# A change to a kernel

A Trainium2 kernel in raw Bass. Each change is traced through the code before it is run; then its result is given, and at the end why.

## The inputs

The reference program's inputs, by name, type and shape:

~~~text
L0_attn_x: float32 [2, 1024, 128]
L0_attn_ln_l_g: float32 [128]
L0_attn_ln_l_b: float32 [128]
L0_attn_ln_g_g: float32 [128]
L0_attn_ln_g_b: float32 [128]
L0_attn_wl_in: float32 [384, 128]
L0_attn_bl_in: float32 [384]
L0_attn_wl_out: float32 [128, 128]
L0_attn_bl_out: float32 [128]
L0_attn_wg_in: float32 [384, 128]
L0_attn_bg_in: float32 [384]
L0_attn_wg_out: float32 [128, 128]
L0_attn_bg_out: float32 [128]
L0_ffn_index_b: int32 [256]
L0_ffn_index_t: int32 [256]
L0_ffn_sw1: float32 [64, 128]
L0_ffn_sb1: float32 [64]
L0_ffn_sw2: float32 [64, 128]
L0_ffn_sb2: float32 [64]
L0_ffn_sw3: float32 [128, 64]
L0_ffn_sb3: float32 [128]
L0_ffn_s_ln_g: float32 [64]
L0_ffn_s_ln_b: float32 [64]
L0_ffn_sg_w: float32 [1, 128]
L0_ffn_sg_b: float32 [1]
L0_ffn_eg_w: float32 [8, 128]
L0_ffn_eg_b: float32 [8]
L0_ffn_exp_bias: float32 [8]
L0_ffn_ew1: float32 [8, 64, 128]
L0_ffn_eb1: float32 [8, 64]
L0_ffn_ew2: float32 [8, 64, 128]
L0_ffn_eb2: float32 [8, 64]
L0_ffn_ew3: float32 [8, 128, 64]
L0_ffn_eb3: float32 [8, 128]
L0_ffn_sel_ln_g: float32 [64]
L0_ffn_sel_ln_b: float32 [64]
L1_attn_w_q: float32 [16, 64, 128]
L1_attn_w_k: float32 [16, 64, 128]
L1_attn_w_v: float32 [16, 64, 128]
L1_attn_w_o: float32 [128, 1024]
L1_ffn_gate_w: float32 [128, 8]
L1_ffn_w1: float32 [8, 128, 512]
L1_ffn_b1: float32 [8, 512]
L1_ffn_w2: float32 [8, 512, 128]
L1_ffn_b2: float32 [8, 128]
L2_attn_ln_w: float32 [2, 128]
L2_attn_ln_b: float32 [2, 128]
L2_attn_Wk: float32 [2, 128, 128]
L2_attn_Wv: float32 [2, 128, 128]
L2_attn_Wr: float32 [2, 128, 128]
L2_attn_Wo: float32 [2, 128, 128]
L2_ffn_wg1: float32 [128, 32]
L2_ffn_bg1: float32 [32]
L2_ffn_wg2: float32 [32, 8]
L2_ffn_w_in: float32 [8, 128, 256]
L2_ffn_w_out: float32 [8, 256, 128]
L3_attn_Wq: float32 [16, 128, 8]
L3_attn_Wk: float32 [16, 128, 8]
L3_attn_Wv: float32 [16, 128, 8]
L3_attn_gn_weight: float32 [128]
L3_attn_gn_bias: float32 [128]
L3_attn_Wout: float32 [128, 128]
L3_ffn_Wg: float32 [128, 8]
L3_ffn_W1: float32 [8, 128, 256]
L3_ffn_b1: float32 [8, 256]
L3_ffn_W2: float32 [8, 256, 128]
L3_ffn_b2: float32 [8, 128]
~~~

## The kernel

This version passes the check below. Parts that the changes do not touch are left out, as marked.

~~~python
from contextlib import ExitStack
import concourse.bass as bass
from concourse import mybir
F32 = mybir.dt.float32
I32 = mybir.dt.int32
BF16 = mybir.dt.bfloat16
ALU = mybir.AluOpType
ACT = mybir.ActivationFunctionType
AX = mybir.AxisListType
P = 128
D = 128
B = 2
T = 1024
NT = B * T // P
TB = T // P
GT = 4
NG = NT // GT
GW = GT * P
# ... lines 19 to 22 left out
        self.eng, self.sem, self.base, self.k, self.turn, self.per = eng, sem, 0, 0, None, 0
# ... lines 24 to 26 left out
        at = self.base + self.k
        self.eng.wait_ge(self.sem, at if self.turn is None else self.turn * self.per + at)
    def loop(self, turn, per, first=0):
# ... lines 30 to 33 left out
class Core:
# ... lines 35 to 40 left out
        self.ident = self.sb("ident", [P, P])
        self.stat = self.sb("stat", [P, NT, 6])
        self.small = self.sb("small", [P, 24, NT])
        self.ps = ctx.enter_context(nc.psum_tensor("ps", [P, 8, 512], F32))
# ... lines 45 to 56 left out
        self.zeros = self.sb("zeros", [P, GW], BF16)
        self.future = self.sb("future", [P, P], BF16)
    def sb(self, name, shape, dt=F32):
        return self.ctx.enter_context(self.nc.sbuf_tensor(name, shape, dt))
# ... lines 61 to 63 left out
        sem, start = self.shared[name]
# ... lines 65 to 68 left out
    def sem(self, name):
        return self.ctx.enter_context(self.nc.semaphore(name))
def carve(area, *shapes):
    at, out = 0, []
# ... lines 73 to 88 left out
    for _ in range(3):
# ... lines 90 to 95 left out
        ins = dve.bn_stats(stat[:, bass.ds(g * (GT * 6) + j * 6, 6)], x[:, bass.ds(g * GW + j * D, D)])
    k.stats_given = True
    return ins
def row_stats(dve, st, src, stat, n, width, sm, inner=False, given=False):
    if not given:
        for i in range(n):
            last = dve.bn_stats(stat[:, i, :], src[:, i, :])
# ... lines 103 to 124 left out
        self.sem, self.start = sem, start
# ... lines 126 to 133 left out
def norm_vector(dve, st, k, s, inner=False, src=None, dst=None):
    src = k.x if src is None else src
    dst = k.xn if dst is None else dst
# ... lines 137 to 139 left out
        ins = dve.tensor_scalar(dst[:, t, :], src[:, t, :], mean[:, t:t + 1], rstd[:, t:t + 1],
                                ALU.subtract, ALU.mult)
# ... lines 142 to 153 left out
def norm_scalar(act, k, s, scale=None, bias=None):
    for g in range(NG):
        act.wait_ge(s.turned.sem, s.turned.at(g + 1))
        dst, src = k.xnT[:, g * GW:(g + 1) * GW], k.ps[:, 6 + g % 2, :]
# ... lines 158 to 162 left out
def front_stats(dve, st, k, g0, g1, inner=False):
    lo, hi = g0 * GT, g1 * GT
    sm = k.small
    for t in range(lo, hi):
        ins = dve.bn_aggr(sm[:, 0:2, t], k.stat[:, t, :])
    st.done(ins)
    mean, var, v, rstd, t, w, r2, both = (sm[:, i, lo:hi] for i in range(8))
# ... lines 170 to 182 left out
        ins = dve.tensor_scalar(k.xn[:, t, :], k.x[:, t, :], mean, rstd, ALU.subtract, ALU.mult)
    ins.then_inc(norm.rows.sem, 1)
def front_turn(pe, k, norm, g, bank=6):
    pe.wait_ge(norm.rows.sem, norm.rows.at(g + 1))
    for j in range(GT):
        ins = pe.transpose(k.ps[:, bank, j * P:(j + 1) * P], k.xn[:, g * GT + j, :], k.ident[:, :])
    ins.then_inc(norm.turned.sem, 1)
def front_out(act, k, norm, g, bank=6, scale=None, bias=None):
    act.wait_ge(norm.turned.sem, norm.turned.at(g + 1))
    dst, src = k.xnT[:, g * GW:(g + 1) * GW], k.ps[:, bank, :]
    if scale is None:
        ins = act.activation(dst, src, ACT.Copy)
    else:
        ins = act.activation(dst, src, ACT.Identity, bias=bias, scale=scale)
# ... lines 197 to 236 left out
def moe_logits(pe, k, s, g0, g1):
# ... lines 238 to 242 left out
    for t in range(g0 * GT, g1 * GT):
        cols = slice(t * P, (t + 1) * P)
        lhs, rhs = (w.glowT[:, cols], w.wg2[:, :]) if s.gate == "gelu" else (k.xnT[:, cols], w.gate[:, :])
        ins = pe.matmul(k.ps[:, 6, t * NE:(t + 1) * NE], lhs, rhs, start=True, stop=True)
    ins.then_inc(s.logits.sem, 1)
def moe_top(dve, st, k, s, g0, g1, batch):
    lo, hi = g0 * GT, g1 * GT
# ... lines 250 to 264 left out
    ins = dve.tensor_tensor(R[:, 4], R[:, 0], wide(m1), ALU.subtract)
# ... lines 266 to 280 left out
def moe_tensor(pe, k, s):
    w, nf, S, nxt = s.w, s.nf, s.units, s.nxt
# ... lines 283 to 295 left out
    for n in range(NG * S):
# ... lines 297 to 303 left out
        for j in range(GT):
            ins = pe.matmul(k.ps[:, 2 + e % 4, j * P:(j + 1) * P], w.h[:, n % 2, j * P:(j + 1) * P],
                            w.w2[:, e, f, :], start=(f == 0 and j == 0), stop=(f == nf - 1),
                            skip_group_check=True)
# ... lines 308 to 335 left out
    w, nf, S, nxt = s.w, s.nf, s.units, s.nxt
# ... lines 337 to 365 left out
    w, nf, S, nxt = s.w, s.nf, s.units, s.nxt
# ... lines 367 to 399 left out
class Causal:
    HEADS, DH = 16, 64
# ... lines 402 to 413 left out
        self.scores = k.sem(f"{n}_scores")
        self.negmax = k.sem(f"{n}_negmax")
# ... lines 416 to 424 left out
        q, kT, v, self.pT, self.p, self.o, self.wb, self.den, self.rden, nm = carve(
            k.arena, (B, T), (B, T), (NT, P), (2, TB, GW), (4, T), (GW,), (3, P), (NT, 2), (NT, 2), (8,))
        self.q, self.kT, self.v = q, kT, v
        self.nm = nm.rearrange("p (u h i) -> p u h i", u=2, h=2)
# ... lines 429 to 448 left out
def causal_tensor(pe, k, s):
# ... lines 450 to 453 left out
        at = b * T + g * GW
# ... lines 455 to 462 left out
    def scores(f, b, u):
        if u == 0:
            pe.wait_ge(s.q_out, 2 * f + 1)
            pe.wait_ge(s.kv_out, 4 * f + 1)
        if u == s.FIRST:
            pe.wait_ge(s.q_out, 2 * f + 2)
            pe.wait_ge(s.kv_out, 4 * f + 2)
        for i, qt, _, width in s.spans(u):
            for c in range(0, width, GW):
                n = min(GW, width - c)
                for h in range(2):
                    rows = slice(64 * h, 64 * h + 64)
                    pe.matmul(k.ps[:, 2 * h + i + c // GW, 0:n], s.q[rows, b, qt * P:(qt + 1) * P],
                              s.kT[rows, b, c:c + n], start=True, stop=c + n < width,
                              tile_position=(64 * h, 0), skip_group_check=True)
        for h in range(2):
            for i, qt, _, width in s.spans(u):
                n = (width - 1) % GW + 1
                ins = pe.matmul(k.ps[:, 2 * h + i + (width - 1) // GW, n - P:n], k.ident_bf[:, :], k.future[:, :],
                                start=False, stop=True, skip_group_check=True)
            ins.then_inc(s.scores, 1)
    def turn(f, u, h, first):
        for i, (_, kt, m, at) in enumerate(s.quads(u)):
# ... lines 486 to 493 left out
    def values(f, b, qts, first=False):
        g = qts[0] // GT
        lo, hi = qts[0] % GT * P, (qts[-1] % GT + 1) * P
        unit = {3: s.FIRST, 5: s.FIRST + 2, 7: U}[qts[-1]]
        pe.wait_ge(s.probsT_a, 2 * (f * U) + 2 * unit)
        pe.wait_ge(s.probsT_v, 2 * (f * U) + 2 * unit)
        if not first:
            pe.wait_ge(s.y_used, f * 4 + 2 * g)
        pe.wait_ge(s.kv_out, f * 4 + (3 + g))
        for kt in range(qts[-1] + 1):
            at = max(lo, (kt - g * GT) * P)
            for h in range(2):
                ins = pe.matmul(k.ps[64 * h:64 * h + 64, 6, at:hi], s.v[:, b * TB + kt, 64 * h:64 * h + 64],
                                s.pT[:, h, kt, at:hi], start=(kt == 0), stop=(kt == qts[-1]),
                                tile_position=(0, 64 * h), skip_group_check=True)
                if kt == qts[-1] and qts[-1] % GT == GT - 1:
                    ins.then_inc(s.o_mm, 1)
# ... lines 511 to 520 left out
    def pair(p, first=False, last=False):
        for b in range(B):
            f, begin, end = p * B + b, first and b == 0, last and b == B - 1
# ... lines 524 to 567 left out
    for bank, (what, g) in enumerate((("q", 0), ("k", 0), ("q", 1), ("k", 1), ("v", 0), ("v", 1))):
# ... lines 569 to 574 left out
    pair(0, first=True)
# ... lines 576 to 580 left out
def causal_scalar(act, k, s):
# ... lines 582 to 586 left out
    def exp(f, b, u, first=False):
# ... lines 588 to 597 left out
        for i, (qt, a, m, _) in enumerate(s.quads(u)):
# ... lines 599 to 608 left out
    def pair(p, first=False, last=False):
        for b in range(B):
            f, begin, end = p * B + b, first and b == 0, last and b == B - 1
# ... lines 612 to 631 left out
    pair(0, first=True)
# ... lines 633 to 636 left out
def causal_vector(dve, st, k, s):
# ... lines 638 to 646 left out
    def negmax(f, u):
# ... lines 648 to 654 left out
        for i, (qt, a, m, _) in enumerate(s.quads(u)):
# ... lines 656 to 670 left out
    def pair(p, first=False, last=False):
        for b in range(B):
            f, begin, end = p * B + b, first and b == 0, last and b == B - 1
# ... lines 674 to 687 left out
    for bank, what, g in ((3, "k", 0), (5, "k", 1), (6, "v", 0), (7, "v", 1)):
# ... lines 689 to 692 left out
    pair(0, first=True)
# ... lines 694 to 702 left out
        ins = token_stats(dve, k, g)
# ... lines 704 to 718 left out
        _, self.h, self.kk, self.r, self.states, self.prod, self.decay = carve(
            k.arena, (k.moe_floats,), (NT, D), (NT * P,), (NT * P,), (NT * P,), (NT * P,), (T,))
# ... lines 721 to 751 left out
def mix_scalar(act, k, s):
    w = s.w
    act.wait_ge(w.loaded, w.loads)
    for i in range(s.LAYERS):
        if i:
            norm_scalar(act, k, s.norms[i], scale=w.ln[:, 0, i:i + 1], bias=w.ln[:, 1, i:i + 1])
        for g in range(NG):
# ... lines 759 to 763 left out
            cols = slice(g * GW, (g + 1) * GW)
            act.activation(s.r[:, cols], k.ps[:, 3 * (g % 2) + 2, :], ACT.Sigmoid)
            act.activation(s.kk[:, cols], k.ps[:, 3 * (g % 2), :], ACT.Copy).then_inc(s.k_out, 1)
def mix_vector(dve, st, k, s):
# ... lines 768 to 771 left out
    for i in range(s.LAYERS):
        if i:
            norm_vector(dve, st, k, s.norms[i], src=s.h)
        for g in range(NG):
            n = i * NG + g
            dve.wait_ge(s.k_out, n + 1)
            cols = slice(g * GW, (g + 1) * GW)
            dve.scalar_tensor_tensor(s.kk[:, cols], s.kk[:, cols], 1.0 - s.DECAY, k.ps[:, 3 * (g % 2) + 1, :],
                                     ALU.mult, ALU.mult).then_inc(s.kv, 1)
            if g % (NG // B) == NG // B - 1:
                b = g // (NG // B)
                cols = slice(b * T, (b + 1) * T)
# ... lines 784 to 788 left out
                dve.tensor_tensor(s.prod[:, cols], s.states[:, cols], s.r[:, cols], ALU.mult).then_inc(s.y, 1)
# ... lines 790 to 799 left out
        ins = token_stats(dve, k, g)
    st.done(ins)
    k.stats_given = False
class Retention:
    DH = 8
    CHUNKS = NT // B
    def __init__(self, k, n, w):
# ... lines 807 to 816 left out
        self.scores = k.sem(f"{n}_scores")
# ... lines 818 to 822 left out
        self.sums = k.sem(f"{n}_sums")
# ... lines 824 to 827 left out
        (self.qm, self.kT, self.qd, self.v, self.kd, self.oT, self.vm, self.S, self.KV, self.gr, self.gs) = carve(
            k.arena, (4, NT * P), (NT * P,), (NT * P,), (NT, P), (NT, P), (NT * P,), (2, 544), (P,), (P,),
            (NG * 6,), (10, B))
        self.pT = [v.rearrange("p t d -> p (t d)").rearrange("p (h l) -> p h l", l=P) for v in (k.acc, k.xn)]
    def half(self, i):
# ... lines 833 to 835 left out
def retention_pool(pool, k, s):
    pool.wait_ge(s.free.sem, s.free.at(NG * NE))
    pool.memset(s.vm[:, :, :], 0.0).then_inc(s.cleared, 1)
def retention_tensor(pe, k, s):
    w = s.w
    pe.wait_ge(w.loaded, w.loads)
    pe.wait_ge(s.free.sem, s.free.at(NG * NE))
    for g in range(NG):
        bank, cols = 4 * (g % 2), slice(g * GW, (g + 1) * GW)
# ... lines 845 to 850 left out
        pe.matmul(k.ps[:, bank, :], w.wq[:, :], k.xnT[:, cols], start=True, stop=True).then_inc(s.q_mm, 1)
        if g >= 2:
            pe.wait_ge(s.k_out, g - 1)
        pe.matmul(k.ps[:, bank + 1, :], w.wk[:, :], k.xnT[:, cols], start=True, stop=True).then_inc(s.k_mm, 1)
        if g >= 2:
            pe.wait_ge(s.kv_out, 2 * (g - 1))
        for at, rhs in ((bank + 2, w.wk), (bank + 3, w.wv)):
# ... lines 858 to 862 left out
    def scores(n):
        pe.wait_ge(s.masked, 4 * (n // GT + 1))
        for half in range(2):
            i = 2 * n + half
            if i == 0:
                pe.wait_ge(s.kv_out, 2 * NG)
            if i >= 3:
                pe.wait_ge(s.decayed, i - 2)
            for j in range(2):
                rows = slice(64 * half + 32 * j, 64 * half + 32 * j + 32)
                pe.matmul(k.ps[:, 2 * (i % 3) + j, :], s.kT[rows, n * P:(n + 1) * P],
                          s.qm[rows, :, n * P:(n + 1) * P], start=True, stop=True,
                          tile_position=(rows.start, 0)).then_inc(s.scores, 1)
# ... lines 876 to 883 stand in the diff
            pe.wait_ge(s.state, s.updates(n))
            pe.matmul(k.ps[:, 6, 0:P], s.S, s.qd[:, n * P:(n + 1) * P], start=True, stop=False,
# ... lines 886 to 891 stand in the diff
            for q in range(4):
                ins = pe.matmul(k.ps[32 * q:32 * q + 32, 6, 0:P],
                                s.vm[:, n % 2, P * m + 32 * q:P * m + 32 * q + 32], s.pT[n % 2][:, 4 * q + m, :],
                                start=(c == 0 and m == 0), stop=(m == 3), tile_position=(0, 32 * q),
                                skip_group_check=True)
                if m == 3:
                    ins.then_inc(s.o_mm, 1)
    for i in range(2):
        pe.wait_ge(s.sums, i + 1)
# ... lines 901 to 909 left out
def retention_scalar(act, k, s):
# ... lines 911 to 919 left out
    def spread(n):
# ... lines 921 to 924 left out
        dst = s.vm[:, n % 2, :].rearrange("p (m x) -> p m x", x=P + 8)[:, :, 0:P]
        act.activation(dst.rearrange("p m (q z) -> p m q z", z=32)[:, :, :, 0:8],
                       s.v[:, n, :].rearrange("p (q m d) -> p m q d", m=4, d=8), ACT.Copy).then_inc(s.vm_out, 1)
    spread(0)
    spread(1)
    for n in range(NT):
        act.wait_ge(s.o_mm, 4 * (n + 1))
        act.activation(s.oT[:, n * P:(n + 1) * P], k.ps[:, 6, 0:P], ACT.Copy).then_inc(s.o_out, 1)
        if n + 2 < NT:
            spread(n + 2)
def retention_vector(dve, st, k, s):
# ... lines 936 to 941 left out
    for g in range(NG):
        bank, cols = 4 * (g % 2), slice(g * GW, (g + 1) * GW)
# ... lines 944 to 956 left out
        dve.tensor_copy(s.v[:, g * GT:(g + 1) * GT, :], tiles(k.ps[:, bank + 3, :])).then_inc(s.kv_out, 1)
# ... lines 958 to 960 left out
    for n in range(NT):
        c = n % s.CHUNKS
        for half in range(2):
            i = 2 * n + half
            dve.wait_ge(s.scores, 2 * i + 2)
# ... lines 966 to 970 left out
        if c < s.CHUNKS - 1:
            dve.wait_ge(s.outer, s.updates(n) + 1)
            if c == 0:
                dve.tensor_tensor(s.S, k.ps[:, 7, 0:P], w.block[:, :], ALU.mult).then_inc(s.state, 1)
# ... lines 975 to 987 left out
    dve.tensor_scalar(mean, dm, 0.25, None, ALU.mult).then_inc(s.sums, 1)
    dve.tensor_reduce(G[:, 6, :], parts[:, :, :, 2], AX.X, ALU.add)
    dve.wait_ge(s.sums, 1)
# ... lines 991 to 999 left out
    dve.tensor_tensor(var, G[:, 6, :], dm, ALU.add).then_inc(s.sums, 1)
# ... lines 1001 to 1015 left out
        ins = token_stats(dve, k, g)
# ... lines 1017 to 1050 left out
        ins = pe.matmul(k.ps[0:NE, 1, 0:D], w.bsel[:, q, :], w.ew3[:, q, :], start=(q == 0), stop=(q == NE // 2 - 1))
# ... lines 1052 to 1097 left out
        ins = pe.matmul(k.ps[:, 4, 0:s.M], k.xn[:, t, :], s.hot[:, t, :], start=(t == 0), stop=(t == NT - 1))
# ... lines 1099 to 1106 left out
        ins = pe.matmul(k.ps[:, 5, m * 9:m * 9 + 9], s.xmT[:, m * P:(m + 1) * P], w.score[:, :],
                        start=True, stop=True)
# ... lines 1109 to 1131 left out
        ins = pe.transpose(k.ps[0:NE, 4, m * P:(m + 1) * P], s.rt[:, 8 + m, 0:NE], k.ident[:, :])
# ... lines 1133 to 1139 left out
        ins = pe.matmul(k.ps[:, 5, m * P:(m + 1) * P], s.cT[0:NE, m * P:(m + 1) * P], w.B3[:, :],
                        start=False, stop=True)
# ... lines 1142 to 1152 left out
def l0moe_scalar(act, k, s):
# ... lines 1154 to 1157 left out
    act.activation(s.xmT, k.ps[:, 4, 0:s.M], ACT.Copy).then_inc(s.xm.sem, 1)
# ... lines 1159 to 1162 left out
    for q in range(2):
        act.wait_ge(s.zT_ps.sem, s.zT_ps.at(q + 1))
        act.activation(s.zTs[:, q * 512:(q + 1) * 512], k.ps[:, 6 + q, :], ACT.Copy).then_inc(s.zT.sem, 1)
# ... lines 1166 to 1169 left out
    for q in range(2):
        act.wait_ge(s.zT_ps.sem, s.zT_ps.at(q + 3))
        act.activation(s.zTs[:, q * 512:(q + 1) * 512], k.ps[:, 6 + q, :], ACT.Copy).then_inc(s.zT.sem, 1)
    act.wait_ge(s.zT_ps.sem, s.zT_ps.at(5))
    act.activation(s.cT[0:NE, :], k.ps[0:NE, 4, 0:s.M], ACT.Copy).then_inc(s.zT.sem, 1)
def l0moe_vector(dve, st, k, s):
# ... lines 1176 to 1203 left out
    def by_e(row, lo=0, n=NE):
# ... lines 1205 to 1227 left out
        ins = dve.tensor_tensor(z, z, R[:, 8 + m, 0:NE].unsqueeze(2).broadcast_to([P, NE, s.H]), ALU.mult)
# ... lines 1229 to 1231 left out
        for odd in range(2):
# ... lines 1233 to 1239 left out
    cols = k.ps[:, :, :].rearrange("p a (b c) -> p a b c", c=256)
    for half in range(2):
# ... lines 1242 to 1245 left out
        dve.wait_ge(s.scattered.sem, s.scattered.at(half + 1))
# ... lines 1247 to 1261 left out
        for g in range(half * (NG // 2), (half + 1) * (NG // 2)):
            ins = token_stats(dve, k, g)
        st.done(ins)
class Full:
    HEADS, DH = 16, 8
# ... lines 1267 to 1276 stand in the diff
        self.qk_mm = k.sem(f"{n}_qk_mm")
        self.q_out = k.sem(f"{n}_q_out")
# ... lines 1279 to 1285 left out
        self.stacked = [k.sem(f"{n}_stacked{i}") for i in range(self.SLOTS)]
        self.vg = k.sem(f"{n}_vg")
        self.biased_q = k.sem(f"{n}_biased_q")
        self.ring_full = k.sem(f"{n}_ring_full")
        self.ring_free = k.sem(f"{n}_ring_free")
        self.negmax = k.sem(f"{n}_negmax")
        self.max_parts = k.sem(f"{n}_max_parts")
        self.scores = k.sem(f"{n}_scores")
        self.probs = k.sem(f"{n}_probs")
# ... lines 1295 to 1301 stand in the diff
        self.fT_mm = k.sem(f"{n}_fT_mm")
        self.fT = k.sem(f"{n}_fT")
        self.y_mm = k.sem(f"{n}_y_mm")
        self.y_used = k.sem(f"{n}_y_used")
        self.biased = k.sem(f"{n}_biased")
# ... lines 1307 to 1313 stand in the diff
        self.r32 = k.acc.rearrange("p t d -> p (t d)")
        self.split = parts.bitcast(BF16).rearrange("p (s i n) -> p s i n", s=2, i=3)
        self.acc = k.acc
        self.dram = [k.nc.dram_tensor(f"{n}_parts_{c}", [3, P, NT * P], BF16, kind="Internal").ap() for c in "qk"]
        self.fTs = self.q32
        self.xl, self.qkv, self.olT, self.ind, vs, self.o = carve(
# ... lines 1320 to 1333 stand in the diff
            sp.wait_ge(s.parts, 2 * b + c + 1)
            sp.dma_start(s.dram[c][:, :, b * T:(b + 1) * T].rearrange("i p n -> p i n"),
                         s.split[:, c, :, b * T:(b + 1) * T]).then_inc(s.stored[b], 16)
    def load(slot, head, b):
        sp.dma_start(s.stack[s.MAX_ROW:s.MAX_ROW + 3, slot, 0, :], s.stack[s.MAX_ROW + 3:s.MAX_ROW + 6, slot, 0, :])\
            .then_inc(s.stacked[slot], 16)
        for i in range(3):
            rows = s.stack[3 * i * s.DH:3 * (i + 1) * s.DH, slot, :, :]
            channels = s.dram[0][i, bass.ds(head * s.DH, s.DH), b * T:(b + 1) * T]
            sp.dma_start(rows[:, 0, :], channels.unsqueeze(0).broadcast_to([3, s.DH, T])).then_inc(s.stacked[slot], 16)
            sp.dma_start(rows[:, 1, :], s.dram[1][:, bass.ds(head * s.DH, s.DH), b * T:(b + 1) * T])\
                .then_inc(s.stacked[slot], 16)
    def max_rows(n, slot):
        sp.wait_ge(s.max_parts, n + 1)
        for i in range(3):
            sp.dma_start(s.stack[s.MAX_ROW + i:s.MAX_ROW + i + 1, slot, 0, :], s.nmT[0:TB, slot % 2, i, :])\
                .then_inc(s.stacked[slot], 16)
    def turn(t, last=False):
        for q in range(s.SLOTS):
            if not (last and q == s.SLOTS - 1):
                max_rows(t * s.SLOTS + (q + 1), (q + 1) % s.SLOTS)
            if not last:
                sp.wait_ge(s.scores, t * (s.SLOTS * TB) + (q + 1) * TB)
# ... lines 1357 to 1369 left out
def full_pool(pool, k, s):
# ... lines 1371 to 1375 left out
    pool.memset(s.stack[64:P, :, :, :], 0.0).then_inc(s.biased, 1)
    pool.wait_ge(s.biased, 2)
    pool.memset(s.stack[s.MAX_ROW:s.MAX_ROW + 3, :, 1, :], 1.0).then_inc(s.zeroed, 1)
# ... lines 1379 to 1384 left out
    def fixed_values(n, head, b, place, first):
        if not first:
            pool.wait_ge(s.values, (n - 1) * (TB // 2))
# ... lines 1388 to 1390 left out
    def max_parts(n, number, place):
        a, b, c = (s.nmT[0:TB, place, i, :] for i in range(3))
        full, r, zero = s.nmf[0:TB, :], s.nmr[0:TB, :], k.zeros[0:TB, 0:P]
        pool.wait_ge(s.ring_free, number + 1)
        own.done(pool.tensor_tensor(a, full, zero, ALU.add))
        own.done(pool.tensor_tensor(r, full, a, ALU.subtract))
        own.done(pool.tensor_tensor(b, r, zero, ALU.add))
# ... lines 1398 to 1403 stand in the diff
        pool.wait_ge(s.normalized, n + 1)
    def turn(t, first=False, last=False):
        for q in range(s.SLOTS):
            n = t * s.SLOTS + q
            begin = first and q == 0
            fixed_values(n, t * (s.SLOTS // B) + q // B, q % B, q % 2, first=first and q < 2)
            if not (last and q == s.SLOTS - 1):
                if q == 0 and not first:
# ... lines 1412 to 1421 stand in the diff
        turn(t)
    own.end(s.TURNS - 1)
    turn(s.TURNS - 1, last=True)
    divide(s.PHASES - 1, s.HEADS - 1, B - 1)
def full_tensor(pe, k, s):
# ... lines 1427 to 1444 left out
    for c in range(3):
        ins = pe.matmul(k.ps[:, 4, 4 * c:4 * c + 4], w.wl[:, c, :], s.xl, start=True, stop=True)
    ins.then_inc(s.local_mm, 1)
    pe.wait_ge(s.local, 1)
    pe.matmul(k.ps[:, 5, 0:8], w.block[:, :], s.loc[:, 0, :], start=True, stop=True).then_inc(s.local_mm, 1)
# ... lines 1450 to 1469 stand in the diff
        if not (first and kt < 2):
            pe.wait_ge(s.probs, n * TB + (kt - 1))
        for h in range(s.QH):
            ins = pe.matmul(k.ps[:, 3 + 2 * (kt % 2) + h, :], s.stack[:, slot, 1, kt * P:(kt + 1) * P],
                            s.stack[:, slot, 0, h * GW:(h + 1) * GW], start=True, stop=True)
        ins.then_inc(s.scores, 1)
# ... lines 1476 to 1496 stand in the diff
            n = t * s.SLOTS + q
# ... lines 1498 to 1526 stand in the diff
    for g in range(NG):
        for j in range(GT):
            ins = pe.transpose(k.ps[:, g, j * P:(j + 1) * P], s.acc[:, g * GT + j, :], k.ident[:, :])
# ... lines 1530 to 1544 left out
def full_scalar(act, k, s):
    w = s.w
    act.wait_ge(w.loaded, w.loads)
    for g in range(NG):
# ... lines 1549 to 1555 left out
        act.activation(k.xnT[:, g * GW:(g + 1) * GW], k.ps[:, 6 + g % 2, :], ACT.Identity,
                       bias=w.cols[:, 1:2], scale=w.cols[:, 0:1]).then_inc(s.norm.ready.sem, 1)
# ... lines 1558 to 1566 left out
        ins = act.activation(s.qkv[:, c, :], k.ps[:, 4, 4 * c:4 * c + 4], ACT.Identity,
                             bias=(w.scaled[:, 1:2], w.cols[:, 8:9], w.cols[:, 9:10])[c],
                             scale=(s.DH ** -0.5, 1.0, 1.0)[c])
# ... lines 1570 to 1572 left out
    def o_copy(n, first=False):
        act.wait_ge(s.values, n * (TB // 2) + TB // 2)
# ... lines 1575 to 1580 stand in the diff
            begin = first and q == 0
# ... lines 1582 to 1587 stand in the diff
                bank = 3 + 2 * (kt % 2)
                act.activation(s.pT[:, kt, :], k.ps[:, bank:bank + 2, :].rearrange("p a b -> p (a b)"), ACT.Exp)\
                    .then_inc(s.probs, 1)
    turn(0, first=True)
# ... lines 1592 to 1597 stand in the diff
            .then_inc(s.fT, 1)
def full_vector(dve, st, k, s):
    w = s.w
    dve.wait_ge(w.loaded, w.loads)
    st.done(dve.tensor_scalar(w.scaled[:, 0:1], w.cols[:, 4:5], s.DH ** -0.5, None, ALU.mult))
    dve.tensor_scalar(w.scaled[:, 1:2], w.cols[:, 7:8], s.DH ** -0.5, None, ALU.mult).then_inc(s.biased_q, 1)
    norm_vector(dve, st, k, s.norm, inner=True)
    for b in range(B):
        for c in range(2):
            cols = slice(b * T, (b + 1) * T)
# ... lines 1608 to 1623 left out
    def by_query(c):
        return s.qkv[:, c, :].rearrange("p (b i) -> p b i", b=B).unsqueeze(3).broadcast_to([P, B, 2, 2])
    def by_key(c):
        return s.qkv[:, c, :].rearrange("p (b i) -> p b i", b=B).unsqueeze(2).broadcast_to([P, B, 2, 2])
    dve.tensor_tensor(bij(0), by_query(0), by_key(1), ALU.mult).then_inc(s.local, 1)
# ... lines 1629 to 1637 left out
    st.done(dve.reciprocal(tot, tot))
    st.done(dve.tensor_tensor(bij(6), bij(3), tot.unsqueeze(3).broadcast_to([P, B, 2, 2]), ALU.mult))
    st.done(dve.tensor_tensor(bij(6), bij(6), by_key(2), ALU.mult))
    st.done(dve.memset(s.olT[:, :, :], 0.0))
# ... lines 1642 to 1702 stand in the diff
        x = k.x[:, g * GT:(g + 1) * GT, :]
        dve.tensor_tensor(x, k.ps[:, 4 + g, :].rearrange("p (j d) -> p j d", d=D), x, ALU.add).then_inc(s.y_used, 1)
        dve.wait_ge(s.y_used, g + 1)
        ins = token_stats(dve, k, g)
    st.done(ins)
class Weights:
# ... lines 1709 to 1712 left out
    def load(self, eng, dst, src):
        eng.dma_start(dst, src).then_inc(self.loaded, 16)
# ... lines 1715 to 1733 left out
def build(nc, ins, out, plan):
    with ExitStack() as ctx:
# ... lines 1736 to 1751 left out
        F0.number, F0.numberc, F0.tokens = k.sb("l0_number", [P, 256]), k.sb("l0_numberc", [P, 2]), k.sb("l0_tokens", [P, NT])
        F0.sw3, F0.ew3, F0.sb_rows, F0.bsel, F0.bmask, F0.ln, F0.tmp, F0.tmpc, ib, it, ibc, itc = carve(
            k.arena, (D,), (4, D), (P,), (4, NE), (4, NE), (4,), (256,), (2,), (256,), (256,), (2,), (2,))
        F0.ib, F0.it, F0.ibc, F0.itc = (v.bitcast(I32) for v in (ib, it, ibc, itc))
# ... lines 1756 to 1761 stand in the diff
            last = stages[-1] if stages else None
            early = NG - 1 if last is not None and last[0] == "moe" else 0
# ... lines 1764 to 1781 left out
        for (kind, s), (_, nxt) in zip(stages, stages[1:]):
# ... lines 1783 to 1787 left out
        block = ctx.enter_context(nc.Block())
        def loads():
            for m, dst in (("sw12", F0.sw12), ("ew12", F0.ew12), ("score", F0.score), ("ew3", F0.ew3), ("B3", F0.B3),
                           ("ln", F0.ln), ("bmask", F0.bmask), ("tokens", F0.tokens), ("ibc", F0.ibc), ("itc", F0.itc)):
                yield F0, dst[:], ins[f"l0_{m}"]
            for half in range(2):
                yield F0, F0.sw3[64 * half:64 * half + 64, :], ins["l0_sw3"]
            for m, dst in (("ub", F0.ub), ("eb12", F0.eb12), ("score_b", F0.score_b), ("exp_b", F0.exp_b),
# ... lines 1796 to 1802 stand in the diff
            yield A2, A2.wo[:, :, :], ins["l2_wo"]
            yield A2, A2.ln[:, :, :], ins["l2_ln"]
            for m, dst in (("wq", A3.wq), ("wk", A3.wk), ("wv", A3.wv), ("wo", A3.wo), ("mask", A3.mask),
                           ("kinv", A3.kinv), ("qdec", A3.qdec), ("kdec", A3.kdec), ("block", A3.block),
# ... lines 1807 to 1824 left out
        for w, _, _ in todo + late:
            w.loads += 16
        @block.sync
        def _(sp):
            for g in range(NG):
                sp.dma_start(k.x[:, g * GT:(g + 1) * GT, :], tiles(ins["x"])[:, g * GT:(g + 1) * GT, :]).then_inc(k.x_in, 16)
            for w, dst, src in todo:
                sp.dma_start(dst, src).then_inc(w.loaded, 16)
# ... lines 1833 to 1839 left out
            for w, dst, src in late:
                sp.dma_start(dst, src).then_inc(w.loaded, 16)
# ... lines 1842 to 1847 left out
        def _(pool):
            pool.memset(k.ident[:, :], 0.0).then_inc(k.consts, 1)
# ... lines 1850 to 1854 left out
            pool.memset(k.zeros[:, :], 0.0).then_inc(k.consts, 1)
# ... lines 1856 to 1872 left out
        def _(pe):
# ... lines 1874 to 1890 left out
        def _(act):
# ... lines 1892 to 1905 left out
        def _(dve):
# ... lines 1907 to 1925 left out
def layout(a):
# ... lines 1927 to 1965 left out
        return np.concatenate([first, second], axis=-1)
# ... lines 1967 to 1982 left out
    for n, v in (("ib", a["L0_ffn_index_b"]), ("it", a["L0_ffn_index_t"])):
        out[f"l0_{n}"] = v[None]
        out[f"l0_{n}c"] = v.reshape(-1, P).T
    for n, w_in, w_out in (("wg", a["L0_attn_wg_in"], a["L0_attn_wg_out"]), ("wl", a["L0_attn_wl_in"], a["L0_attn_wl_out"])):
        out[f"l0a_{n}"] = np.concatenate([w_in, w_out]).reshape(4, D, D).transpose(2, 0, 1)
# ... lines 1988 to 1993 stand in the diff
    return out
PLAN = ("l0ffn", "l0attn", "l0ffn", "l1ffn", "l1attn", "l1ffn", "l2ffn", "l2attn", "l2ffn", "l3ffn", "l3attn", "l3ffn")
def kernel(**inputs):
    import numpy as np
# ... lines 1998 to 2000 left out
    arrays, ins = {}, {}
# ... lines 2002 to 2004 left out
        ins[name] = nc.dram_tensor(f"in_{name}", a.shape, mybir.dt.from_np(a.dtype), kind="ExternalInput").ap()
# ... lines 2006 to 2009 left out
~~~

## The check

Each version is built for the chip and then run in the instruction-level simulator with its race detector on. The run must end, and the outputs must be finite and agree with the reference within bounds. A version can fail by a data race, a semaphore race, a deadlock, NaN or inf, wrong values, a read of memory that it has not written, or a refusal by the build. The simulator fills memory that was never written with NaN and refuses most reads of bytes that still belong to an earlier tile. The race detector takes semaphore waits and drains, with what follows from them, as order. Queue order serves between TensorE's matmuls and transposes, except in the row-tile case below; on another engine it does not order a compute instruction's write after an earlier compute instruction's read, whatever the distance. It also counts as data races, when nothing orders them, two engines on one PSUM bank and 32-partition quadrant, reads included; two matmuls from different row tiles of one tiling mode into one bank and quadrant; and two Pool instructions in which different Q7 cores both read or both write the same 16 partitions, the cores being counted from each operand's start partition. A wait on an engine's compute instruction covers its earlier compute instructions. Most reads of SBUF or PSUM bytes last written under another tensor's name are refused, padding included.

## Change 1, to the kernel above

~~~diff
--- before.py
+++ after.py
@@ -876,8 +876,6 @@
     scores(0)
     for n in range(NT):
         c = n % s.CHUNKS
-        if n + 1 < NT:
-            scores(n + 1)
         if n >= 1:
             pe.wait_ge(s.o_out, n)
         if c:
@@ -886,6 +884,8 @@
                       skip_group_check=True)
         if c < s.CHUNKS - 1:
             pe.matmul(k.ps[:, 7, 0:P], s.kd[:, n, :], s.v[:, n, :], start=True, stop=True).then_inc(s.outer, 1)
+        if n + 1 < NT:
+            scores(n + 1)
         pe.wait_ge(s.vm_out, n + 1)
         pe.wait_ge(s.decayed, 2 * n + 2)
         for m in range(4):
@@ -1267,10 +1267,13 @@
     ROWS = 9 * DH
     MAX_ROW = 96
     QH = T // GW
-    RING, SLOTS, PHASES = 3, 4, HEADS * B
+    SLOTS, PHASES = 4, HEADS * B
     TURNS = PHASES // SLOTS
-    MAXIMA = TB * QH
-    STEP = MAXIMA + 1
+    TURNED = 3
+    GROUPS = [(0, 1), (1, 3), (3, 4), None, (4, 5), (5, 7), (7, 8), (8, 10), (10, 11), (11, 13), (13, 14), (14, 16)]
+    STEP = len(GROUPS)
+    GROUPS_AT = {(0, 0): 0, (0, 1): 1, (1, 0): 2, (2, 0): 4, (2, 1): 5, (3, 0): 6, (3, 1): 7, (4, 0): 8, (5, 0): 9,
+                 (6, 0): 10, (7, 1): 11}
     LOADS, MAX_LOADS = 2 * 3 + 1, 3
     def __init__(self, k, n, w):
         self.norm, self.w, self.n = Norm(k, n), w, n
@@ -1295,7 +1298,7 @@
         self.values = k.sem(f"{n}_values")
         self.o_out = k.sem(f"{n}_o_out")
         self.oT_mm = k.sem(f"{n}_oT_mm")
-        self.oT_used = k.sem(f"{n}_oT_used")
+        self.sums_out = k.sem(f"{n}_sums_out")
         self.divisor = k.sem(f"{n}_divisor")
         self.normalized = k.sem(f"{n}_normalized")
         self.pool_steps = k.sem(f"{n}_pool_steps")
@@ -1307,7 +1310,7 @@
         self.q32, self.k32, parts, stacks, self.loc, nm2, self.nm, self.sums, self.rsum, nmT, self.nmr, self.nmf = carve(
             k.arena, (NT * P,), (NT * P,), (2 * 3 * NT * P // 2,), (self.SLOTS * 2 * T // 2,), (20, 8),
             (2 * TB * self.QH,), (TB,), (TB, self.DH + 1), (TB,), (2 * 3 * P // 2,), (P,), (P,))
-        self.nm2 = nm2.rearrange("p (a t h) -> p a t h", a=2, h=self.QH)
+        self.nm2 = nm2.rearrange("p (a i) -> p a i", a=2)
         self.pT, = carve(k.arena, (TB, T))
         self.stack = stacks.bitcast(BF16).rearrange("p (s c n) -> p s c n", s=self.SLOTS, c=2)
         self.nmT = nmT.bitcast(BF16).rearrange("p (a i q) -> p a i q", a=2, i=3)
@@ -1320,14 +1323,14 @@
             k.xn.rearrange("p t d -> p (t d)"), (4,), (3, 4), (B, P), (P,), (2 * TB * (self.DH + 1),), (GW,))
         self.vs = vs.rearrange("p (a t e) -> p a t e", a=2, e=self.DH + 1)
         self.v = k.xnT.rearrange("p (t d) -> p t d", d=P)
-    def item(self, t, q, i, alone=False):
-        at = (4 if not alone else 0) if i is None else i + (i >= 4 and q != -2)
+    def group(self, t, q, j, alone=False):
         if t is None:
-            number = at + (self.MAXIMA if q == -1 else 0)
-            return number, number % self.RING, number - self.RING + 1
-        place = self.STEP * q + at
-        number = t * (self.STEP * self.SLOTS) + (self.MAXIMA + self.STEP + place)
-        return number, place % self.RING, number - (1 if place < 2 else self.RING - 1)
+            number = j - (q == -2 and j > self.TURNED) + (q == -1) * (self.STEP - 1)
+            return number, number - (0 if q == -2 and j == self.TURNED + 1 else 1)
+        number = 2 * self.STEP - 1 + (t * self.SLOTS + q) * self.STEP + (0 if alone else j)
+        return number, number - (0 if alone else 1)
+    def start(self, t, q):
+        return 2 * self.STEP - 1 + (t * self.SLOTS + q) * self.STEP
 def full_sync(sp, k, s):
     def store(b):
         for c in range(2):
@@ -1398,6 +1401,7 @@
         pool.tensor_tensor(c, r, b, ALU.subtract).then_inc(s.max_parts, 1)
         pool.wait_ge(s.max_parts, n + 1)
     def divide(n, head, b):
+        pool.wait_ge(s.sums_out, n + 1)
         pool.wait_ge(s.divisor, n + 1)
         pool.tensor_tensor(s.acc[:, b * TB:(b + 1) * TB, bass.ds(head * s.DH, s.DH)], s.sums[:, :, 0:s.DH],
                            s.rsum[:, :].unsqueeze(2).broadcast_to([P, TB, s.DH]), ALU.mult).then_inc(s.normalized, 1)
@@ -1412,10 +1416,10 @@
                     pool.wait_ge(s.stacked[s.SLOTS - 1], t * lap)
                 if q:
                     pool.wait_ge(s.stacked[q - 1], t * lap + lap)
-                max_parts(n + 1, s.item(t, q, None, last and q == s.SLOTS - 2)[0], (q + 1) % 2)
+                max_parts(n + 1, s.group(t, q, s.TURNED, last and q == s.SLOTS - 2)[0], (q + 1) % 2)
             if not begin:
                 divide(n - 1, t * (s.SLOTS // B) + (q - 1) // B, (q - 1) % B)
-    max_parts(0, s.item(None, -1, None)[0], 0)
+    max_parts(0, s.group(None, -1, s.TURNED)[0], 0)
     turn(0, first=True)
     with pool.Fori(1, s.TURNS - 1) as t:
         own.loop(t, s.SLOTS * 3, first=1)
@@ -1450,20 +1454,23 @@
     pe.wait_ge(s.v_out, NG)
     pe.wait_ge(s.local, 2)
     lap = 16 * (s.LOADS + s.MAX_LOADS)
-    def by_query(t, q, i, slot, laps):
-        _, bank, free = s.item(t, q, i)
-        qt, half = divmod(i, s.QH)
-        if i == 0:
+    def maxima(t, q, j, slot, laps):
+        _, free = s.group(t, q, j)
+        if j == 0:
             pe.wait_ge(s.stacked[slot], laps * lap + 16 * s.LOADS)
         if not (t is None and free <= 0):
             pe.wait_ge(s.ring_free, free)
-        pe.matmul(k.ps[:, bank, :], s.stack[:, slot, 0, qt * P:(qt + 1) * P],
-                  s.stack[:, slot, 1, half * GW:(half + 1) * GW], start=True, stop=True).then_inc(s.ring_full, 1)
+        lo, hi = s.GROUPS[j]
+        for i in range(lo, hi):
+            qt, half = divmod(i, s.QH)
+            ins = pe.matmul(k.ps[:, 2 if hi - lo == 1 else i - lo, :], s.stack[:, slot, 0, qt * P:(qt + 1) * P],
+                            s.stack[:, slot, 1, half * GW:(half + 1) * GW], start=True, stop=True)
+        ins.then_inc(s.ring_full, 1)
     def turn_max(t, q, n, alone=False):
-        _, bank, free = s.item(t, q, None, alone)
+        _, free = s.group(t, q, s.TURNED, alone)
         pe.wait_ge(s.negmax, n + 1)
         pe.wait_ge(s.ring_free, free)
-        pe.transpose(k.ps[0:TB, bank, 0:P], s.nm, k.ident[:, :]).then_inc(s.ring_full, 1)
+        pe.transpose(k.ps[0:TB, 0, 0:P], s.nm, k.ident[:, :]).then_inc(s.ring_full, 1)
     def by_key(n, kt, slot, laps, first):
         if kt == 0:
             pe.wait_ge(s.stacked[slot], laps * lap + lap)
@@ -1476,21 +1483,24 @@
     def values(n, m, place, first=False):
         if m == 0:
             pe.wait_ge(s.vg, n + 1)
-            if not first:
-                pe.wait_ge(s.oT_used, n)
-            pe.matmul(k.ps[:, 7, :], k.zeros[:, 0:P], k.zeros[:, :], start=True, stop=False, skip_group_check=True)
+            if first:
+                pe.matmul(k.ps[:, 7, :], k.zeros[:, 0:P], k.zeros[:, :], start=True, stop=True)
+            else:
+                pe.wait_ge(s.sums_out, n)
+                pe.wait_ge(s.divisor, n)
         pe.wait_ge(s.probs, n * TB + (2 * m + 2))
         for h in range(s.QH):
             for odd in range(2):
                 at = 32 * (2 * h + odd)
                 ins = pe.matmul(k.ps[at:at + s.DH + 1, 7, :], s.vs[:, place, 2 * m + odd, :],
-                                s.pT[:, 2 * m + odd, h * GW:(h + 1) * GW], start=False, stop=(m == TB // 2 - 1),
+                                s.pT[:, 2 * m + odd, h * GW:(h + 1) * GW], start=(m == 0), stop=(m == TB // 2 - 1),
                                 tile_position=(0, at), skip_group_check=True)
         ins.then_inc(s.values, 1)
     def by_token(n):
         pe.wait_ge(s.o_out, n + 1)
         for j in range(GT):
-            ins = pe.transpose(k.ps[:, 7, j * P:(j + 1) * P], s.o[:, j * P:(j + 1) * P], k.ident[:, :])
+            ins = pe.matmul(k.ps[:, 7, j * 18:(j + 1) * 18], s.o[:, j * P:(j + 1) * P], w.sel[:, :],
+                            start=True, stop=True)
         ins.then_inc(s.oT_mm, 1)
     def turn(t, first=False, last=False):
         for q in range(s.SLOTS):
@@ -1498,29 +1508,32 @@
             begin = first and q == 0
             more = not (last and q >= s.SLOTS - 2)
             for kt in range(TB):
-                if more:
-                    by_query(t, q, 2 * kt, (q + 2) % s.SLOTS, t + (1 if q >= 2 else 0))
-                by_key(n, kt, q, t, begin)
-                if more:
-                    by_query(t, q, 2 * kt + 1, (q + 2) % s.SLOTS, t + (1 if q >= 2 else 0))
+                for place in range(2):
+                    if more and (kt, place) in s.GROUPS_AT:
+                        maxima(t, q, s.GROUPS_AT[kt, place], (q + 2) % s.SLOTS, t + (1 if q >= 2 else 0))
+                    if place == 0:
+                        by_key(n, kt, q, t, begin)
                 if kt == 1 and not (last and q == s.SLOTS - 1):
                     turn_max(t, q, n + 1, alone=not more)
                 if kt == 1 and not begin:
+                    values(n - 1, 2, (q - 1) % 2)
                     values(n - 1, 3, (q - 1) % 2)
                 if kt == 2 and not begin:
                     by_token(n - 1)
-                if kt in (4, 6, 7):
-                    values(n, (4, 6, 7).index(kt), q % 2, first=begin)
-    for i in range(s.MAXIMA):
-        by_query(None, -2, i, 0, 0)
-    for i in range(s.MAXIMA):
-        by_query(None, -1, i, 1, 0)
-        if i == 3:
-            turn_max(None, -1, 0)
+                if kt == 6:
+                    values(n, 0, q % 2, first=begin)
+                    values(n, 1, q % 2)
+    for q in (-2, -1):
+        for j in range(s.STEP):
+            if j != s.TURNED:
+                maxima(None, q, j, q + 2, 0)
+            elif q == -1:
+                turn_max(None, q, 0)
     turn(0, first=True)
     with pe.Fori(1, s.TURNS - 1) as t:
         turn(t)
     turn(s.TURNS - 1, last=True)
+    values(s.PHASES - 1, 2, 1)
     values(s.PHASES - 1, 3, 1)
     by_token(s.PHASES - 1)
     pe.wait_ge(s.normalized, s.PHASES)
@@ -1575,6 +1588,13 @@
         if not first:
             act.wait_ge(s.oT_mm, n)
         act.activation(s.o, k.ps[:, 7, :], ACT.Copy).then_inc(s.o_out, 1)
+    def sums(n, first=False):
+        act.wait_ge(s.oT_mm, n + 1)
+        if not first:
+            act.wait_ge(s.normalized, n)
+        act.activation(s.sums[:, :, :].rearrange("p (h j) e -> p j h e", h=s.QH),
+                       k.ps[:, 7, 0:18 * GT].rearrange("p (j h e) -> p j h e", h=s.QH, e=s.DH + 1), ACT.Copy)\
+            .then_inc(s.sums_out, 1)
     def turn(t, first=False):
         for q in range(s.SLOTS):
             n = t * s.SLOTS + q
@@ -1582,6 +1602,8 @@
             for kt in range(TB):
                 if kt == 2 and not begin:
                     o_copy(n - 1, first=first and q == 1)
+                if kt == 4 and not begin:
+                    sums(n - 1, first=first and q == 1)
                 act.wait_ge(s.scores, n * TB + (kt + 1))
                 if not begin:
                     act.wait_ge(s.values, n * (TB // 2) + (kt // 2 + 1 - TB // 2))
@@ -1592,6 +1614,7 @@
     with act.Fori(1, s.TURNS) as t:
         turn(t)
     o_copy(s.PHASES - 1)
+    sums(s.PHASES - 1)
     for g in range(NG):
         act.wait_ge(s.fT_mm, g + 1)
         act.activation(s.fTs[:, g * GW:(g + 1) * GW], k.ps[:, g, :], ACT.Identity, bias=w.cols[:, 6:7])\
@@ -1642,61 +1665,57 @@
     st.done(dve.memset(s.ind[0:1, :], 0.0))
     dve.memset(s.ind[0:1, 0:2], 1.0)
     dve.tensor_reduce(s.olT[:, :, 0:2], bij(6), AX.X, ALU.add).then_inc(s.local, 1)
-    def piece(t, q, i, place):
-        number, bank, _ = s.item(t, q, i)
-        qt, half = divmod(i, s.QH)
-        dve.wait_ge(s.ring_full, number + 1)
-        dve.tensor_reduce(s.nm2[:, place, qt, half:half + 1], k.ps[:, bank, :], AX.X, ALU.max, negate=True)\
-            .then_inc(s.ring_free, 1)
+    def maxima(t, q, j, place):
+        lo, hi = s.GROUPS[j]
+        dve.wait_ge(s.ring_full, s.group(t, q, j)[0] + 1)
+        dve.tensor_reduce(s.nm2[:, place, lo:hi], k.ps[:, 2:3, :] if hi - lo == 1 else k.ps[:, 0:2, :],
+                          AX.X, ALU.max, negate=True).then_inc(s.ring_free, 1)
     def both_halves(done, turned, place):
         dve.wait_ge(s.ring_free, done)
         if turned is not None:
             dve.wait_ge(s.ring_full, turned)
-        dve.tensor_reduce(s.nm, s.nm2[:, place, :, :], AX.X, ALU.min).then_inc(s.negmax, 1)
+        dve.tensor_reduce(s.nm, s.nm2[:, place, :].rearrange("p (t h) -> p t h", h=s.QH), AX.X, ALU.min).then_inc(s.negmax, 1)
     def max_out(t, q, n, alone=False):
-        number, bank, _ = s.item(t, q, None, alone)
-        dve.wait_ge(s.ring_full, number + 1)
+        dve.wait_ge(s.ring_full, s.group(t, q, s.TURNED, alone)[0] + 1)
         if t is not None:
             dve.wait_ge(s.max_parts, n)
             dve.wait_ge(s.negmax, n + 1)
-        dve.tensor_copy(s.nmf[0:TB, :], k.ps[0:TB, bank, 0:P]).then_inc(s.ring_free, 1)
-    def sums(n, first=False):
+        dve.tensor_copy(s.nmf[0:TB, :], k.ps[0:TB, 0, 0:P]).then_inc(s.ring_free, 1)
+    def divisors(n, first=False):
         dve.wait_ge(s.oT_mm, n + 1)
         if not first:
             dve.wait_ge(s.normalized, n)
-        dve.tensor_reduce(s.sums[:, :, :].rearrange("p (h j) e -> p j h e", h=s.QH),
-                          k.ps[:, 7, :].rearrange("p (j h o z) -> p j h z o", j=GT, h=s.QH, o=2)[:, :, :, 0:s.DH + 1, :],
-                          AX.X, ALU.add).then_inc(s.oT_used, 1)
-        dve.wait_ge(s.oT_used, n + 1)
-        dve.reciprocal(s.rsum[:, :], s.sums[:, :, s.DH]).then_inc(s.divisor, 1)
+        dve.reciprocal(s.rsum[:, :].rearrange("p (h j) -> p j h", h=s.QH),
+                       k.ps[:, 7, 0:18 * GT].rearrange("p (j h e) -> p j h e", h=s.QH, e=s.DH + 1)[:, :, :, s.DH])\
+            .then_inc(s.divisor, 1)
     def turn(t, first=False, last=False):
         for q in range(s.SLOTS):
             n = t * s.SLOTS + q
             begin = first and q == 0
             more = not (last and q >= s.SLOTS - 2)
             if not (last and q == s.SLOTS - 1):
-                start, _, _ = s.item(t, q, 0)
-                both_halves(start, start - 12, (q + 1) % 2)
+                both_halves(s.start(t, q), s.start(t, q) - (s.STEP - s.TURNED - 1), (q + 1) % 2)
             for kt in range(TB):
-                if kt == 3 and not begin:
-                    sums(n - 1, first=first and q == 1)
-                if more:
-                    piece(t, q, 2 * kt, q % 2)
-                    piece(t, q, 2 * kt + 1, q % 2)
+                if kt == 4 and not begin:
+                    divisors(n - 1, first=first and q == 1)
+                for place in range(2):
+                    if more and (kt, place) in s.GROUPS_AT:
+                        maxima(t, q, s.GROUPS_AT[kt, place], q % 2)
                 if kt == 1 and not (last and q == s.SLOTS - 1):
                     max_out(t, q, n + 1, alone=not more)
-    for i in range(s.MAXIMA):
-        piece(None, -2, i, 0)
-    both_halves(s.MAXIMA, None, 0)
-    for i in range(s.MAXIMA):
-        piece(None, -1, i, 1)
-        if i == 3:
-            max_out(None, -1, 0)
+    for q in (-2, -1):
+        for j in range(s.STEP):
+            if j != s.TURNED:
+                maxima(None, q, j, q + 2)
+            elif q == -1:
+                max_out(None, q, 0)
+        if q == -2:
+            both_halves(s.STEP - 1, None, 0)
     turn(0, first=True)
     with dve.Fori(1, s.TURNS - 1) as t:
         turn(t)
     turn(s.TURNS - 1, last=True)
-    sums(s.PHASES - 1)
+    divisors(s.PHASES - 1)
     dve.wait_ge(s.biased, 1)
     for g in range(NG):
         dve.wait_ge(s.y_mm, g + 1)
@@ -1756,6 +1775,7 @@
         F0.prep, F0.prep_mm = k.sem("l0_prep"), k.sem("l0_prep_mm")
         A0 = Weights(k, "l0a")
         A0.wg, A0.wl, A0.cols = k.sb("l0a_wg", [P, 4, P]), k.sb("l0a_wl", [P, 4, P]), k.sb("l0a_cols", [P, 10])
+        A0.sel = k.sb("l0a_sel", [P, 18])
         A0.block, A0.bo, A0.blo, A0.scaled = k.sb("l0a_block", [P, P]), k.sb("l0a_bo", [P, D]), k.sb("l0a_blo", [1, D]), k.sb("l0a_scaled", [P, 2])
         stages = []
         for n, name in enumerate(plan):
@@ -1796,7 +1816,8 @@
                            ("b3", F0.b3), ("ib", F0.ib), ("it", F0.it)):
                 row = ins[f"l0_{m}"]
                 yield F0, dst[:], row.broadcast_to([P, row.shape[1]])
-            for m, dst in (("wg", A0.wg), ("wl", A0.wl), ("cols", A0.cols), ("block", A0.block), ("blo", A0.blo)):
+            for m, dst in (("wg", A0.wg), ("wl", A0.wl), ("cols", A0.cols), ("block", A0.block), ("blo", A0.blo),
+                           ("sel", A0.sel)):
                 yield A0, dst[:], ins[f"l0a_{m}"]
             yield A0, A0.bo[:], ins["l0a_bo"].broadcast_to([P, D])
             yield A2, A2.kvr[:, :, :, :], ins["l2_kvr"]
@@ -1988,6 +2009,11 @@
     out["l0a_cols"] = np.stack([a["L0_attn_ln_g_g"], a["L0_attn_ln_g_b"], a["L0_attn_ln_l_g"], a["L0_attn_ln_l_b"],
                                 *a["L0_attn_bg_in"].reshape(3, D), *a["L0_attn_bl_in"].reshape(3, D)], axis=1)
     out["l0a_block"] = out["l3_block"]
+    columns = 9 * (np.arange(4) // 2)[:, None] + np.arange(9)[None, :]
+    out["l0a_sel"] = np.zeros((4, 32, 18), np.float32)
+    for quarter in range(4):
+        out["l0a_sel"][quarter, np.arange(9), columns[quarter]] = 1.0
+    out["l0a_sel"] = out["l0a_sel"].reshape(P, 18)
     out["l0a_bo"], out["l0a_blo"] = a["L0_attn_bg_out"][None], a["L0_attn_bl_out"][None]
     out["l1_gate"], out["l3_gate"] = a["L1_ffn_gate_w"], a["L3_ffn_Wg"]
     out["l2_wg1"], out["l2_wg2"], out["l2_bg1"] = a["L2_ffn_wg1"], a["L2_ffn_wg2"], a["L2_ffn_bg1"][:, None]
~~~

### Trace

1. The hunks in order.
 - Retention PE: `scores(n + 1)` moves below the bank 6 state matmul and the bank 7 outer matmul.
 - Full constants: `RING`/`MAXIMA` become `GROUPS`, `GROUPS_AT`, `STEP`=12, `TURNED`=3.
 - `oT_used` becomes `sums_out`; `nm2` is flattened to (a, 16); `item` becomes `group`/`start`.
 - Pool: `divide` also waits on `sums_out`, and `max_parts` takes new numbers.
 - PE: grouped `maxima` in banks 0-2, the zero matmul only once, `start=(m == 0)` in `values`, `by_token` as a matmul with `w.sel`, and a new schedule.
 - ACT: a new `sums` reads bank 7. DVE: grouped reductions, and `divisors` reads bank 7.
 - `A0.sel` is allocated, loaded and laid out.

2. Retention move. For n=0, `scores(1)` has i=2,3 in banks 4,5 and 0,1, with `decayed` ≥ 1 for i=3. For n=1, i=4,5 wait on `decayed` ≥ 2 and 3. Does the later issue close a cycle? DVE at step n waits on scores 2i+2, whose largest value is 4n+4; those come from `scores(n)`, issued in trip n-1. Trip n of PE waits first on `o_out` n and `state` for earlier chunks, which DVE and ACT reach without `scores(n+1)`. Banks 0-5 do not touch the open bank 6 group, so this closes.

3. Group numbering. Prologue q=-2: j=0,1,2 give 0,1,2 and j=4..11 give 3..10. q=-1 gives 11..22, with the turned one at 14. `start(0,0)` = 23, which agrees with 2*12-1. DVE emits the same order: for a turn, `GROUPS_AT` gives 0,1,2, then `turn_max`/`max_out` at kt=1 is 3, then 4..11. Counts agree.

4. Are ring banks overwritten early? Singles use bank 2, pairs banks 0 and 1, the turned group bank 0. In a turn the order is single, pair, single, turned, single, pair, and so on to pair 11, so the previous user of a bank is number N-2. `free` = N-1 means groups 0..N-2 are freed. In q=-2, j=4 (number 3) follows single number 2 in bank 2; its `free` is 3, which covers it. The last turned group with `alone` has number `start`, `free` = `start`, and so covers pair 11 in bank 0. No collision here.

5. `nm2` and `nm`. `both_halves` at t=0,q=0 waits `ring_free` ≥ 23 and `ring_full` ≥ 15, the turned group 14 having read `nm`. Later writes into the `nm2` place just read follow `dve.wait_ge(s.negmax, n + 1)` in `max_out`; in the prologue the `ring_full` wait for group 14 follows PE's wait on `negmax`. The write after read is ordered. Shapes: [P,2,512] to [P,2], [P,1,512] to [P,1].

6. Does the new schedule deadlock? Phase n: PE at kt=1 issues `values(n-1,2)` and `values(n-1,3)`, needing probs 8(n-1)+6 and +8, which ACT makes by kt=7 of n-1. ACT at kt=2 does `o_copy(n-1)` on values 4n; PE `by_token` waits `o_out` n; ACT `sums(n-1)` at kt=4 waits `oT_mm` n; PE at kt=6 waits `sums_out` n and `divisor` n. ACT at kt=0 needs values 4n-3, kt=2 needs 4n-2, both issued at kt=6 of n-1. PE at kt=4 needs probs 8n+3, ACT's kt=2, which is free after `o_copy`. Pool's `divide(n-1)` waits both semaphores and gives `normalized`. No cycle appears.

7. Bank 7 contents. The first `values` issues `pe.matmul(k.ps[:, 7, :], k.zeros..., start=True, stop=True)`, so all 128 x 512 are written. With `start=(m == 0)` each of the four quadrants sees one start per phase, in partitions at..at+8; the Trainium skill's PSUM page puts a start's clearing on bank x quadrants, so the four do not disturb each other. Rows 9..31 keep zeros or earlier `by_token` values in columns 0:72, finite. `o_copy` reads them, but `sel` has zero rows there.

8. `sel` values. Quarter 2h+odd maps row 32*quarter+e to column 9h+e, so odd parts are added. Output column j*18+9h+e matches "p (j h e)", and query tile h*4+j matches "p (h j) e". `l0a_sel` is [128,18] and its load is yielded under `A0`. The arithmetic is right.

9. Who reads bank 7 after `by_token`? ACT `sums`:
 `act.wait_ge(s.oT_mm, n + 1)`, `act.wait_ge(s.normalized, n)`, then `act.activation(... k.ps[:, 7, 0:18 * GT] ...)` with `.then_inc(s.sums_out, 1)`.
 DVE `divisors`: `dve.wait_ge(s.oT_mm, n + 1)`, `dve.wait_ge(s.normalized, n)`, then `dve.reciprocal(... k.ps[:, 7, 0:18 * GT] ...)` with `.then_inc(s.divisor, 1)`.
 Both read all 128 partitions of bank 7. Is one ordered after the other? Take phase 0, read during phase 1. Both wait `oT_mm` ≥ 1 and, being first (`q == 1`), nothing else. `sums_out` is waited on only by Pool's `divide` and PE's `values`; `divisor` likewise.

10. Could an indirect chain order them? Before `divisors(0)`, DVE in phase 1 has waited on `ring_full` for groups 0..7 of that phase; PE has issued these through kt=3, after `by_key` waits on probs up to 8+2. ACT increments those probs at kt 0 and 1, before `sums` at kt=4. In the other direction ACT has waited on scores up to kt=3 and on values, none of which follows `divisors`. PE's waits on `sums_out` and `divisor` come only at kt=6. So no chain joins the two. A middle phase has the same `normalized` wait on both sides, and that value comes from the previous phase's `divide`. At the end `sums(31)` and `divisors(31)` again share only `oT_mm` and `normalized`.

11. Is read against read harmless? The Trainium skill's PSUM page says a ScalarE read with a VectorE read of one bank x quadrant raises `PSUM_COLLISION`, reads included. The removed code had DVE alone read the bank, first for the sums, then the reciprocal from SBUF.

12. Remaining: `sums` rewriting `s.sums` and `divisors` rewriting `rsum` wait `normalized` n, so Pool's reads are over. PE reuses bank 7 after both semaphores. These close.

13. Weighing: ring, values and `sel` hold together. The one fault is the pair of unordered bank 7 reads by ACT and DVE, present on every phase, first in phase 1 after `by_token(0)`. Being unordered by any semaphore, it should be reported as a PSUM bank conflict, before any comparison of values.

Verdict before the run: it fails with a data race (chance of passing: 5 in 100).

### Result

The version failed with a data race.

~~~text
PsumBankConflict: PSUM bank conflict (core 0): DVE READ(ps) and the earlier Activation READ(ps) both use PSUM bank 7, partitions 0-31, and nothing orders them: the earlier instruction is Activation instruction #47 and engine DVE is only synchronized with Activation instructions through #44.
Prior Instruction I-8977 : ACT Activation wait:S[s1_oT_mm]>=1 out=[dt.float32@arena_set+14536:[[19840, 128], [9, 4], [36, 2], [1, 9]]] in=[dt.float32@ps_set+3584:[[4096, 128], [1, 72]], 0, 1, 0] func=ActivationFunctionType.Copy  update:S[s1_sums_out]++1
Current Instruction I-12464 : DVE Reciprocal wait:S[s1_oT_mm]>=1 out=[dt.float32@arena_set+14608:[[19840, 128], [1, 4], [4, 2]]] in=[dt.float32@ps_set+3592:[[4096, 128], [9, 8]]]  update:S[s1_divisor]++1
~~~

## Trying a fix

Steps 9 and 10 found it: Activation #47, incrementing `s1_sums_out`, and `DVE Reciprocal` both read bank 7 after only `s1_oT_mm`>=1; DVE's order reaches only #44. `divisors` must wait for `sums_out` instead; this covers `oT_mm`, and the final call shares it.

~~~diff
--- before.py
+++ after.py
@@ -1683,5 +1683,5 @@
         dve.tensor_copy(s.nmf[0:TB, :], k.ps[0:TB, 0, 0:P]).then_inc(s.ring_free, 1)
     def divisors(n, first=False):
-        dve.wait_ge(s.oT_mm, n + 1)
+        dve.wait_ge(s.sums_out, n + 1)
         if not first:
             dve.wait_ge(s.normalized, n)
~~~

`sums_out` at n + 1 follows ACT's read and its wait on `oT_mm`, so the two reads become ordered in every phase. The risk is a cycle: ACT's `sums` needs scores only through kt=3, and PE's groups through kt=3 need only maxima that DVE reduces before `divisors`, so none appears. PE already waits on both semaphores before reusing bank 7. A hidden fault elsewhere, as in the moved retention scores, is the remaining doubt. Chance of passing: 88 in 100.

The patched version passed the check.

The run confirms that waiting on `sums_out` orders the two bank 7 reads without a deadlock, within the simulator; the patched version was not run on a chip. The patch cures the fault and gives up the freedom of the reciprocal to start before ACT's read has completed. Both direct readers remain, and the `sums_out` waits in `divide` and `values` are now implied by `divisor`. No printed place needs the same mending. The moved retention scores passed with the rest but were not tested alone.

## Why change 1 failed

The PSUM page of the Trainium skill has the rule that two engines must not access one bank and quadrant at the same time, reads included; the check reports such a pair when nothing orders them, and a common wait on the producer does not order them. Before the change DVE alone read the by-token result. On a chip overlapping reads do harm: that page reports `PSUM_COLLISION` and mostly wrong data for a ScalarE read with a VectorE read (this kernel on a chip: not run).

The trace in hindsight. The forecast of the verdict was right. Steps 9 and 10 decided it. Step 10 does not mention `o_out`, through which DVE is also ordered after `o_copy(0)`; its conclusion stands.

Step 11 is false in "DVE alone read the bank": ACT's `act.activation(s.o, k.ps[:, 7, :], ACT.Copy)` also stood there, ordered through `o_out` and `oT_mm`. DVE alone read the by-token result.

The patched version keeps the grouped ring, the new `values` schedule, `w.sel` and the moved retention scores, so the doubts of steps 2 to 8 are settled for the simulator, though for no hunk alone. Step 2 gives no line for the `masked` wait, whose increments are left out.

To carry over. When a change splits the reading of one PSUM result between ScalarE and VectorE, look for a wait, or a chain of waits, from one reader to the other: a shared wait on the producer does not order them, and two reads of one bank and quadrant with no order between them can collide.
